# A change to a kernel

A Trainium2 kernel in Tile. Each change is traced through the code before it is run; then its result is given, and at the end why.

## The inputs

From the reference program:

~~~python
kernel_name = 'mk_adj_seq_d4_adj_128_1134f4'
~~~

The reference program's inputs, by name, type and shape:

~~~text
x: float32 [8, 2048, 128]
adj: int32 [2048, 2048]
L0_gnn_Wq: float32 [128, 128]
L0_gnn_Wk: float32 [128, 128]
L0_gnn_Wv: float32 [128, 128]
L0_gnn_Wo: float32 [128, 128]
L0_gnn_bo: float32 [128]
L0_gnn_ln1_g: float32 [128]
L0_gnn_ln1_b: float32 [128]
L0_gnn_W1: float32 [128, 256]
L0_gnn_b1: float32 [256]
L0_gnn_W2: float32 [256, 128]
L0_gnn_b2: float32 [128]
L0_gnn_ln2_g: float32 [128]
L0_gnn_ln2_b: float32 [128]
L1_gnn_Wq: float32 [128, 128]
L1_gnn_Wk: float32 [128, 128]
L1_gnn_Wv: float32 [128, 128]
L1_gnn_Wo: float32 [128, 128]
L1_gnn_bo: float32 [128]
L1_gnn_ln1_g: float32 [128]
L1_gnn_ln1_b: float32 [128]
L1_gnn_W1: float32 [128, 256]
L1_gnn_b1: float32 [256]
L1_gnn_W2: float32 [256, 128]
L1_gnn_b2: float32 [128]
L1_gnn_ln2_g: float32 [128]
L1_gnn_ln2_b: float32 [128]
L2_gnn_W: float32 [128, 128]
L2_gnn_a_src: float32 [128]
L2_gnn_a_dst: float32 [128]
L2_gnn_ln_gamma: float32 [128]
L2_gnn_ln_beta: float32 [128]
L3_gnn_W: float32 [128, 128]
L3_gnn_a_src: float32 [128]
L3_gnn_a_dst: float32 [128]
L3_gnn_ln_gamma: float32 [128]
L3_gnn_ln_beta: float32 [128]
~~~

## The kernel

This version passes the check below. Parts that the changes do not touch are left out, as marked.

~~~python
from contextlib import ExitStack
import concourse.bass as bass
import concourse.tile as tile
from concourse import mybir
from concourse.masks import make_identity
from concourse._compat import with_exitstack
F32 = mybir.dt.float32
F16 = mybir.dt.float16
BF16 = mybir.dt.bfloat16
FP8 = mybir.dt.float8e4
I32 = mybir.dt.int32
AF = mybir.ActivationFunctionType
ALU = mybir.AluOpType
AX = mybir.AxisListType
P = 128
B, N, D = 8, 2048, 128
NT = N // P
NH = 8
HD = 16
FF = 256
NEG = -1e30
CLAMP = 1e29
EPS = 1e-5
SLOPE = 0.2
NB = 8
CHUNK = 4 * NB * (D + 1)
KVB = 6
AHEAD = 3
SCALED = 2
BASE, MANY, FOLD = 28, 16, 2
CAPS = [BASE + FOLD, 23, 21, 20, 19, 18, 18, 17, 16, 16, 15, 14, 14, 13, 12, 11]
SEG = 128
BINS = 64
SUM_MIN, SUM_MAX = 1e-25, 1e30
def split(s, n):
    k = -(-s // n)
    return [s // k + (i < s % k) for i in range(k)]
def pieces(t, n):
    res, k = [], 0
    for m in split(CAPS[t] if t > 0 else BASE, n):
        res.append((k, m, False))
        k += m
    if t == 0:
        res.insert(1, (BASE, FOLD, True))
    return res
@with_exitstack
def sparse_path(ctx: ExitStack, tc: tile.TileContext, ins: dict, out: bass.AP, flag: bass.AP):
    nc = tc.nc
    const = ctx.enter_context(tc.tile_pool(name="const", bufs=1))
    work = ctx.enter_context(tc.tile_pool(name="work", bufs=2))
    small = ctx.enter_context(tc.tile_pool(name="small", bufs=2))
    dram = ctx.enter_context(tc.tile_pool(name="dram", bufs=1, space=bass.MemoryType.DRAM))
    pacc = ctx.enter_context(tc.tile_pool(name="pacc", bufs=2, space=bass.MemoryType.PSUM))
    pw = ctx.enter_context(tc.tile_pool(name="pw", bufs=1, space=bass.MemoryType.PSUM))
    pm = ctx.enter_context(tc.tile_pool(name="pm", bufs=3, space=bass.MemoryType.PSUM))
    def misc():
        return pm.tile([P, 512], F32, tag="m", name="m")
    ident = const.tile([P, P], F32, name="ident")
    make_identity(nc, ident)
    ident_bf = const.tile([P, P], BF16, name="ident_bf")
    nc.vector.tensor_copy(ident_bf, ident)
    ones_bf = const.tile([P, P], BF16, name="ones_bf")
    nc.vector.memset(ones_bf, 1.0)
    center = const.tile([P, P], F32, name="center")
    nc.vector.tensor_scalar_add(center, ident, -1.0 / P)
    onesc = const.tile([P, 1], F32, name="onesc")
    nc.vector.memset(onesc, 1.0)
    half = const.tile([P, 4], F32, name="half")
    nc.vector.memset(half, -0.5)
    spread = const.tile([P, P], F32, name="spread")
# ... lines 71 to 74 left out
    merge = const.tile([P, P], F32, name="merge")
# ... lines 76 to 79 left out
    group = const.tile([P, P // MANY], F32, name="group")
# ... lines 81 to 83 left out
    eps = const.tile([P, 1], F32, name="eps")
    nc.vector.memset(eps, (EPS / D) ** 0.5)
    iota1 = const.tile([P, N], F16, name="iota1")
    nc.gpsimd.iota(iota1, [[1, N]], base=1, channel_multiplier=0, allow_small_or_imprecise_dtypes=True)
    node = const.tile([P, NT], F32, name="node")
    nc.gpsimd.iota(node, [[P, NT]], base=0, channel_multiplier=1, allow_small_or_imprecise_dtypes=True)
    bufs = [const.tile([P, CHUNK], F32, name=f"kv{i}") for i in range(KVB)]
    turn = [-1]
    def buffer():
        turn[0] += 1
        return bufs[turn[0] % KVB]
    kept = [dram.tile([P, B * P], F32, name=f"kept{t}") for t in range(NT)]
    perm = const.tile([P, NT], I32, name="perm")
    lists = const.tile([P, sum(CAPS)], I32, name="lists")
    lmask = const.tile([P, sum(CAPS)], F32, name="lmask")
    lmask_bf = const.tile([P, sum(CAPS)], BF16, name="lmask_bf")
    first = [sum(CAPS[:t]) for t in range(NT)]
    s_own = const.tile([P, NT, B], F32, name="s_own")
    over = const.tile([P, 2, NT], F32, name="over")
    found = dram.tile([N, N // SEG * 8], F32, name="found")
    dmin = const.tile([P, 4, NT], F32, name="dmin")
    dmax = const.tile([P, 4, NT], F32, name="dmax")
    pair = pw.tile([P, 512], F32, name="pair")
    def load(name, shape, src=None):
        t = const.tile(shape, F32, name=f"w_{name}")
        nc.scalar.dma_start(t, ins[name] if src is None else src)
        return t
    spare = [0, work.tile([P, NB * 2 * D], F32, tag="rows", name="spare", bufs=1)]
    def line(n):
        if spare[0] + n > NB * 2 * D:
            spare[:] = [0, work.tile([P, B, D], F32, tag="xn", name="spare1", bufs=1)]
            spare[1] = spare[1].rearrange("p b d -> p (b d)")
        spare[0] += n
        return spare[1][:1, spare[0] - n : spare[0]]
    def row(name, n):
        t = line(n)
        nc.scalar.dma_start(t, ins[name].rearrange("p a b -> p (a b)") if n > D else ins[name])
        return t
    W = {}
# ... lines 123 to 132 left out
    for l in (2, 3):
        W[l] = {
            "h": const.tile([P, D + 2], F32, name=f"w_L{l}_h"),
# ... lines 136 to 140 left out
    last_g = const.tile([P, D], F32, name="last_g")
    last_b = const.tile([P, D], F32, name="last_b")
# ... lines 143 to 146 left out
    def parts(row, k):
        n = row.shape[-1]
        t = const.tile([P, n], BF16, name=f"parts_{k}")
        nc.vector.memset(t, 0.0)
        for i in range(3):
            h = part.bitcast(BF16)[:, :n]
            nc.vector.tensor_copy(h, row)
            nc.vector.tensor_copy(t[32 * i : 32 * i + 1, :], h)
            if i < 2:
                nc.vector.tensor_sub(row, row, h)
        return t
    def fold(w, gain, offset_col, columns):
        pr = pair
        nc.tensor.matmul(pr[:1, :columns], offset_col, w[:, :columns], start=True, stop=True)
        yield
        r = line(columns)
        nc.vector.tensor_copy(r, pr[:1, :columns])
        nc.vector.tensor_scalar_mul(w[:, :columns], w[:, :columns], gain)
        return r
    def centered(w):
        m = small.tile([P, 1], F32, tag="mean", name="mean")
        m = m[: w.shape[0], :]
        nc.vector.tensor_reduce(m, w, axis=AX.X, op=ALU.add)
        nc.vector.tensor_scalar_mul(m, m, -1.0 / D)
        nc.vector.tensor_scalar_add(w, w, m)
    def residual(gain, k):
        t = const.tile([P, P], F32, name=f"res_{k}")
        nc.vector.tensor_scalar_mul(t, center, gain)
        return t
# ... lines 176 to 221 left out
    def width(l):
        return NB * (2 * D if l < 2 else D + 1)
    tables = [dram.tile([N, width(l)], F32, name=f"table{l}") for l in range(4)]
    x_rows = ins["x_nodes"]
    def state_tile():
        return work.tile([P, B, P], F32, tag="xT", name="xT", bufs=3)
    def load_state(t):
        xT = state_tile()
        nc.sync.dma_start(xT.rearrange("p b n -> p (b n)"), kept[t])
        return xT
    def gather(l, at, dst):
        nc.gpsimd.indirect_dma_start(
            out=dst, out_offset=None, in_=tables[l][:, :],
            in_offset=bass.IndirectOffsetOnAxis(ap=lists[:, at : at + 1], axis=0),
            bounds_check=N - 1, oob_is_err=False,
        )
    def transpose4(src):
        pt = misc()
        for j in range(4):
            nc.tensor.transpose(pt[:, j * P : (j + 1) * P], src[:, j, :], ident)
        return pt.rearrange("p (b c) -> p b c", c=P)
    def fetch_state(t, box):
        x = work.tile([P, B, D], F32, tag="xn", name="xs", bufs=1)
        nc.gpsimd.indirect_dma_start(
            out=x.rearrange("p b d -> p (b d)"), out_offset=None, in_=x_rows,
            in_offset=bass.IndirectOffsetOnAxis(ap=perm[:, t : t + 1], axis=0),
        )
        box["x"] = state_tile()
        for _ in range(3):
            yield
        for i in range(0, B, 4):
            pt = transpose4(x[:, i : i + 4, :])
            yield
            nc.scalar.copy(box["x"][:, i : i + 4, :], pt)
        box["ready"] = True
        yield
    def find_lists(t):
        every = work.tile([P, N // SEG * 8], F32, tag="cand", name="cand", bufs=3)
        nc.gpsimd.indirect_dma_start(
            out=every, out_offset=None, in_=found,
            in_offset=bass.IndirectOffsetOnAxis(ap=perm[:, t : t + 1], axis=0),
        )
        for _ in range(12):
            yield
        s = CAPS[t] if t > 0 else BASE + FOLD * (P // MANY)
        rounds = s // 8 + 1
        top = small.tile([P, 48], F32, tag="top", name="top")
        for r in range(rounds):
            nc.vector.max(top[:, 8 * r : 8 * r + 8], every)
            if r + 1 < rounds:
                nc.vector.match_replace(every, top[:, 8 * r : 8 * r + 8], every, 0.0)
            if r % 3 == 2:
                yield
        nc.vector.tensor_copy(over[:, 1, t : t + 1], top[:, s : s + 1])
        if t == 0:
            few = small.tile([P, 1], F32, tag="few", name="few", bufs=1)
            nc.vector.tensor_single_scalar(few, node[:, 0:1], float(MANY), op=ALU.is_ge)
            nc.vector.scalar_tensor_tensor(
                over[:, 1, 0:1], top[:, BASE : BASE + 1], few, over[:, 1, 0:1],
                op0=ALU.mult, op1=ALU.max,
            )
            pf = misc()[:, : s - BASE]
            nc.tensor.matmul(pf, spread, top[:, BASE:s], start=True, stop=True)
            own = small.tile([P, P // MANY, FOLD], F32, tag="own", name="own", bufs=1)
            nc.vector.tensor_mul(
                own, pf.rearrange("p (g i) -> p g i", i=FOLD),
                group[:, :, None].to_broadcast([P, P // MANY, FOLD]),
            )
            s = CAPS[0]
            nc.vector.tensor_reduce(
                top[:, BASE:s], own.rearrange("p g i -> p i g"), axis=AX.X, op=ALU.add
            )
        sl = slice(first[t], first[t] + s)
        nc.vector.tensor_scalar(lmask[:, sl], top[:, :s], 0.0, NEG, op0=ALU.is_equal, op1=ALU.mult)
        nc.vector.tensor_copy(lmask_bf[:, sl], lmask[:, sl])
        far = small.tile([P, 48], F32, tag="far", name="far")
        nc.vector.tensor_scalar(
            far[:, :s], top[:, :s], 0.0, float(2 * N), op0=ALU.is_equal, op1=ALU.mult
        )
        nc.vector.scalar_tensor_tensor(
            lists[:, sl], top[:, :s], -1.0, far[:, :s], op0=ALU.add, op1=ALU.add
        )
        yield
    def reciprocal_sums(l, t, w, columns, folded):
        sums = small.tile([P, columns], F32, tag="sums", name="sums")
        n = CAPS[t] if t > 0 else BASE
        nc.vector.tensor_reduce(
            sums, w[:, :n, :].rearrange("p s c -> p c s"), axis=AX.X, op=ALU.add
        )
        if t == 0:
            ps = misc()[:, :columns]
            for i in range(FOLD):
                nc.tensor.matmul(ps, merge, folded[:, i, :], start=i == 0, stop=i == FOLD - 1)
            nc.vector.tensor_add(sums, sums, ps)
        nc.vector.tensor_reduce(dmin[:, l, t : t + 1], sums, axis=AX.X, op=ALU.min)
        nc.vector.tensor_reduce(dmax[:, l, t : t + 1], sums, axis=AX.X, op=ALU.max)
        nc.vector.reciprocal(sums, sums)
        return sums
    def normed(z, dst):
        yield
        ss = small.tile([P, 4], F32, tag="ss", name="ss", bufs=3)
# ... lines 323 to 327 left out
        rs = small.tile([P, 4], F32, tag="rs", name="rs", bufs=3)
# ... lines 329 to 333 left out
        yield
    def put_rows(l, t, rows):
        nc.gpsimd.indirect_dma_start(
            out=tables[l][:, :],
            out_offset=bass.IndirectOffsetOnAxis(ap=perm[:, t : t + 1], axis=0),
            in_=rows[:, : width(l)], in_offset=None,
        )
    def project(l, i, xT, rows, t):
        w = W[l]
        if l < 2:
            for h in range(0, 4, 2):
                pp = misc().rearrange("p (b c) -> p b c", c=2 * D)
                if w["bias"] is not None:
                    nc.tensor.matmul(
                        pp, ones_bf, w["bias"][:, None, D:].to_broadcast([P, 2, 2 * D]),
                        start=True, stop=False, skip_group_check=True,
                    )
                for j in range(2):
                    nc.tensor.matmul(
                        pp[:, j, :], xT[:, i + h + j, :], w["qkv"][:, D:],
                        start=w["bias"] is None and j == 0, stop=True, skip_group_check=True,
                    )
                yield
                at = (i + h) * 2 * D
                nc.scalar.copy(rows[:, at : at + 512], pp.rearrange("p b c -> p (b c)"))
        else:
            pp = misc().rearrange("p (b c) -> p b c", c=D)
            nc.tensor.matmul(
                pp, ones_bf, w["bias"][:, None, :D].to_broadcast([P, 4, D]),
                start=True, stop=False, skip_group_check=True,
            )
            ps = misc()[:, :8].rearrange("p (b c) -> p b c", c=2)
            for j in range(4):
                nc.tensor.matmul(
                    pp[:, j, :], xT[:, i + j, :], w["h"][:, :D],
                    start=False, stop=True, skip_group_check=True,
                )
            nc.tensor.matmul(
                ps, ones_bf, w["bias"][:, None, D:].to_broadcast([P, 4, 2]),
                start=True, stop=False, skip_group_check=True,
            )
            for j in range(4):
                nc.tensor.matmul(
                    ps[:, j, :], xT[:, i + j, :], w["h"][:, D:], start=False, stop=True,
                    skip_group_check=True,
                )
            yield
            nc.scalar.copy(rows[:, i * D : (i + 4) * D], pp.rearrange("p b c -> p (b c)"))
            nc.scalar.copy(rows[:, NB * D + i : NB * D + i + 4], ps[:, :, 0])
            nc.scalar.copy(s_own[:, t, i : i + 4], ps[:, :, 1])
    def state_done(l, t, box):
        box["halves"] = box.get("halves", 0) + 1
        if box["halves"] == 2:
            nc.sync.dma_start(kept[t], box["x"].rearrange("p b n -> p (b n)"))
            put_rows(l + 1, t, box["rows"])
    def attention_begin(l, t, box):
        wt = W[l]
        while "ready" not in box:
            yield
        xT = box["x"]
        if t == 0:
            qf = work.tile([P, NB, D], F32, tag="q", name="qf")
        box["q"] = q = work.tile([P, NB, D], F32, tag="q", name="q")
        for i in range(0, NB, 4):
            pq = misc().rearrange("p (b c) -> p b c", c=D)
            if wt["bias"] is not None:
                nc.tensor.matmul(
                    pq, ones_bf, wt["bias"][:, None, :D].to_broadcast([P, 4, D]),
                    start=True, stop=False, skip_group_check=True,
                )
            for j in range(4):
                nc.tensor.matmul(
                    pq[:, j, :], xT[:, i + j, :], wt["qkv"][:, :D],
                    start=wt["bias"] is None and j == 0, stop=True, skip_group_check=True,
                )
            yield
            nc.scalar.copy(q[:, i : i + 4, :], pq)
        box["asked"] = True
        yield
        if t == 0:
            box["qf"] = qf
            for i in range(0, NB, 4):
                pq = misc()
                nc.tensor.matmul(
                    pq, spread, q[:, i : i + 4, :].rearrange("p b d -> p (b d)"), start=True, stop=True
                )
                yield
                nc.scalar.copy(qf[:, i : i + 4, :].rearrange("p b d -> p (b d)"), pq)
            yield
    def attention_chunk(l, c):
        box, t, k, ns = c["box"], c["t"], c["k"], c["ns"]
        if k == 0:
            box["acc"] = pacc.tile([P, NB // 4, 512], F32, tag="acc", name="acc")
            box["w"] = work.tile([P, max(CAPS), NB * NH], F32, tag="w", name="w", bufs=1)
# ... lines 428 to 432 left out
        sc = small.tile([P, 2, NB * NH], F32, tag="sc", name="sc", bufs=3)
# ... lines 434 to 442 left out
        yield
        vv = kv[:, :, :, D:].rearrange("p s b (j h) -> p (s b) j h", h=NH)
        nc.vector.tensor_mul(
            vv, vv,
            w[:, k : k + ns, :].rearrange("p s (b h) -> p (s b) h", h=NH)[:, :, None, :]
            .to_broadcast([P, ns * NB, HD, NH]),
        )
        yield
        for i in range(ns):
            for j in range(NB // 4):
                nc.tensor.matmul(
                    acc[:, j, :], merge if c["folded"] else ident, kv[:, i, 4 * j : 4 * j + 4, D:],
                    start=k + i == 0, stop=c["last"] and i == ns - 1,
                )
            yield
    def sums(l, t, box):
        folded = box["w"][:, BASE:, :] if l < 2 else box.get("wf")
        box["r"] = reciprocal_sums(l, t, box["w"], NB * (NH if l < 2 else 1), folded)
    def outputs(l, t, box):
        r, acc = box["r"], box["acc"]
        box["o"] = o = work.tile([P, NB, D], F32, tag="o", name="o", bufs=1)
        if l < 2:
            nc.vector.tensor_mul(
                o.rearrange("p b (j h) -> p b j h", h=NH),
                acc.rearrange("p a (b j h) -> p (a b) j h", j=HD, h=NH),
                r.rearrange("p (b h) -> p b h", h=NH)[:, :, None, :].to_broadcast([P, NB, HD, NH]),
            )
        else:
            nc.vector.tensor_mul(
                o, acc.rearrange("p a (b c) -> p (a b) c", c=D),
                r[:, :, None].to_broadcast([P, NB, D]),
            )
        if l < 3:
            box["rows"] = work.tile([P, NB * 2 * D], F32, tag="rows", name="rows", bufs=1)
    def attention_tail(l, t, box, i):
        wt = W[l]
        xT = box["x"]
        oT = work.tile([P, 4, P], F32, tag="oT", name="oT")
        pt = transpose4(box["o"][:, i : i + 4, :])
        yield
        nc.scalar.copy(oT, pt)
        yield
        z = misc().rearrange("p (b c) -> p b c", c=D)
# ... lines 486 to 497 left out
        n1 = work.tile([P, 4, D], F32, tag="n", name="n1")
        yield from normed(z, n1)
        n1T = work.tile([P, 4, P], F32, tag="nT", name="n1T")
# ... lines 501 to 504 left out
        hT = work.tile([P, 2, 4, P], F32, tag="hT", name="hT", bufs=1)
# ... lines 506 to 532 left out
        n2 = work.tile([P, 4, D], F32, tag="n", name="n2")
        yield from normed(y, n2)
        pt = transpose4(n2)
        yield
        nc.scalar.copy(xT[:, i : i + 4, :], pt)
        yield
        yield from project(l + 1, i, xT, box["rows"], t)
        yield
        state_done(l, t, box)
    def gat_chunk(l, c):
        box, t, k, ns = c["box"], c["t"], c["k"], c["ns"]
        if k == 0:
            box["acc"] = pacc.tile([P, NB // 4, 512], F32, tag="acc", name="acc")
            at, n = (0 if t % 2 == 0 else 512 - NB * CAPS[t]), CAPS[t]
            box["w"] = pair[:, at : at + NB * n].rearrange("p (s b) -> p s b", b=NB)
        acc, w = box["acc"], box["w"]
        hs = c["buf"]
        e = misc()[:, : ns * NB].rearrange("p (s b) -> p s b", b=NB)
        at = first[t] + k
        nc.tensor.matmul(
            e, ident_bf, lmask_bf[:, at : at + ns, None].to_broadcast([P, ns, NB]),
            start=True, stop=False,
        )
        nc.tensor.matmul(
            e, spread if c["folded"] else ident, s_own[:, t, None, :].to_broadcast([P, ns, NB]),
            start=False, stop=False,
        )
        nc.tensor.matmul(e, ident, hs[:, :, NB * D :], start=False, stop=True)
        wc = w[:, k : k + ns, :]
        wa = small.tile([P, 4, NB], F32, tag="wa", name="wa")
        wb = small.tile([P, 4, NB], F32, tag="wb", name="wb")
        nc.scalar.activation(wa[:, :ns, :], e, AF.Exp)
        nc.scalar.activation(wb[:, :ns, :], e, AF.Exp, scale=SLOPE)
        yield
        nc.vector.tensor_max(wc, wa[:, :ns, :], wb[:, :ns, :])
        if c["folded"]:
            box["wf"] = small.tile([P, FOLD, NB], F32, tag="wf", name="wf", bufs=1)
            nc.vector.tensor_max(box["wf"], wa[:, :ns, :], wb[:, :ns, :])
        ws = small.tile([P, 4, SCALED], F32, tag="ws", name="ws")
        nc.vector.tensor_max(
            ws[:, :ns, :], wa[:, :ns, NB - SCALED :], wb[:, :ns, NB - SCALED :]
        )
        yield
        hv = hs[:, :, : NB * D].rearrange("p s (b c) -> p s b c", b=NB)
        nv = NB - SCALED
        nc.vector.tensor_mul(
            hv[:, :, :nv, :], hv[:, :, :nv, :], wc[:, :, :nv, None].to_broadcast([P, ns, nv, D])
        )
        for i in range(ns):
            for b in range(nv, NB):
                nc.scalar.mul(hv[:, i, b, :], hv[:, i, b, :], ws[:, i, b - nv : b - nv + 1])
        yield
        left = -(-ns // 2)
        if ns > 1:
            nc.vector.tensor_add(hv[:, : ns - left], hv[:, : ns - left], hv[:, left:ns])
        yield
        for i in range(left):
            for j in range(NB // 4):
                nc.tensor.matmul(
                    acc[:, j, :], merge if c["folded"] else ident, hv[:, i, 4 * j : 4 * j + 4, :],
                    start=k + i == 0, stop=c["last"] and i == left - 1,
                )
        yield
    def gat_tail(l, t, box, i):
        wt = W[l]
        xT = box["x"]
# ... lines 599 to 611 left out
        n2 = work.tile([P, 4, D], F32, tag="n", name="n2")
        yield from normed(y, n2)
        if l == 2:
            pt = transpose4(n2)
            yield
            nc.scalar.copy(xT[:, i : i + 4, :], pt)
            yield
            yield from project(3, i, xT, box["rows"], t)
            yield
            state_done(l, t, box)
        else:
            for _ in range(4):
                yield
# ... lines 625 to 627 left out
            nc.gpsimd.indirect_dma_start(
                out=out[i // 4],
                out_offset=bass.IndirectOffsetOnAxis(ap=perm[:, t : t + 1], axis=0),
                in_=n2.rearrange("p b d -> p (b d)"), in_offset=None,
            )
    def start():
        adj = [bufs[3 + i // 2][:, i % 2 * N : (i % 2 + 1) * N].bitcast(I32) for i in range(6)]
        xs = [bufs[0][:, i * B * D : (i + 1) * B * D] for i in range(4)]
        xTs = [bufs[1][:, i * B * D : (i + 1) * B * D] for i in range(4)]
# ... lines 637 to 639 left out
        falling = small.tile([P, BINS], F16, tag="falling", name="falling", bufs=1)
# ... lines 641 to 644 left out
        earlier = small.tile([P, P], BF16, tag="earlier", name="earlier", bufs=1)
# ... lines 646 to 648 left out
        steps = small.tile([P, NT + 1], F32, tag="steps", name="steps", bufs=1)
# ... lines 650 to 652 left out
        def load_adj(t):
            if t < NT:
                nc.sync.dma_start(adj[t % 6], ins["adj"][t * P : (t + 1) * P, :])
        def load_x(t):
            if t < NT:
                nc.sync.dma_start(xs[t % 4], x_rows[t * P : (t + 1) * P, :])
        def turned(t):
            return xTs[t % 4].rearrange("p (b n) -> p b n", n=P)
        def turn_x(t):
            if t >= NT:
                return
            xn = xs[t % 4].rearrange("p (b d) -> p b d", d=D)
            for i in range(0, B, 4):
                nc.scalar.copy(turned(t)[:, i : i + 4, :], transpose4(xn[:, i : i + 4, :]))
            load_x(t + 4)
        def first_rows(t):
            xT = turned(t)
            for i in range(0, B, 4):
                for _ in project(0, i, xT, tops[t % 2], t):
                    pass
            nc.scalar.dma_start(tables[0][t * P : (t + 1) * P, :], tops[t % 2])
        none = small.tile([P, NT], F32, tag="none", name="none", bufs=1)
        left = small.tile([P, NT], F32, tag="left", name="left", bufs=1)
        same = small.tile([P, NT, BINS], BF16, tag="same", name="same", bufs=1)
        more = small.tile([P, NT, BINS], BF16, tag="more", name="more", bufs=1)
        places = pacc.tile([P, NT, BINS], F32, tag="acc", name="places")
        hb = NT // 2
        def add(lhsT, rhs, a, b):
            for i in range(0, NT, hb):
                lo, hi = max(a, i), min(b, i + hb)
                if lo < hi:
                    nc.tensor.matmul(
                        places[:, lo:hi, :], lhsT, rhs[:, None, :].to_broadcast([P, hi - lo, BINS]),
                        start=False, stop=False, skip_group_check=True,
                    )
        nil = small.tile([P, 1], F32, tag="nil", name="nil", bufs=1)
        nc.vector.memset(nil, 0.0)
        zero = small.tile([P, BINS], BF16, tag="zero", name="zero", bufs=1)
# ... lines 691 to 696 left out
        def zeros(src, dst):
            junk = work.tile([P, src.shape[-1]], BF16, tag="o", name="junk", bufs=1)
            nc.scalar.activation(junk, src, AF.Relu, bias=onesc, scale=-1.0, accum_out=dst)
        def neighbours(t):
            val = work.tile([P, N], F16, tag="val", name="val")
# ... lines 702 to 706 left out
            cand = work.tile([P, N // SEG, 8], F32, tag="cand", name="cand", bufs=3)
# ... lines 708 to 712 left out
        def count(t):
            d = small.tile([P, 1], F32, tag="d", name="d")
            nc.vector.tensor_scalar_max(d, none[:, t : t + 1], float(N - BINS + 1))
            nc.vector.tensor_scalar(same[:, t], falling, d, None, op0=ALU.is_equal)
            nc.vector.tensor_scalar(more[:, t], falling, d, None, op0=ALU.is_gt)
            add(ones_bf, more[:, t], 0, NT)
            add(earlier, same[:, t], t, t + 1)
            add(ones_bf, same[:, t], t + 1, NT)
# ... lines 721 to 741 left out
        rank = small.tile([P, NT], F32, tag="rank", name="rank", bufs=1)
        nc.vector.tensor_reduce(rank, picked, axis=AX.X, op=ALU.add)
# ... lines 744 to 748 left out
        lo1 = small.tile([P, NT], F32, tag="lo1", name="lo1", bufs=1)
# ... lines 750 to 754 left out
        both = small.tile([P, NT, 2, NT], BF16, tag="both", name="both", bufs=1)
# ... lines 756 to 760 left out
        for t in range(NT):
            low = small.tile([P, P], BF16, tag="low", name="low", bufs=3)
# ... lines 763 to 767 left out
        part1 = small.tile([P, NT], F32, tag="part1", name="part1", bufs=1)
        nc.vector.tensor_copy(part1, pn[:, :NT])
        nc.vector.tensor_add(perm, part1, pn[:, NT : 2 * NT])
        nc.vector.scalar_tensor_tensor(
            over[:, 0, :], left, float(N - N // SEG * 8), none, op0=ALU.add, op1=ALU.subtract
        )
        for i in (3, 4, 5):
            nc.scalar.copy(bufs[i], nil.to_broadcast([P, CHUNK]))
    threads = []
    tails = []
    pace = [1.0, 0.0]
    def advance(group):
        for g in list(group):
            if next(g, 0) == 0:
                group.remove(g)
    def slot():
        advance(threads)
        pace[1] += pace[0]
        while pace[1] >= 1:
            pace[1] -= 1
            advance(tails)
    def drain():
        while threads or tails:
            advance(threads)
            advance(tails)
    def tail(l, t, box, chunks_left):
        while tails:
            advance(tails)
        stages = (28, 28, 18, 20)[l]
        pace[:] = [max(1.0, stages / (3 * max(chunks_left, 1))), 0.0]
        def rest():
            for _ in range(2 if l < 2 else 3):
                yield
            outputs(l, t, box)
            part = attention_tail if l < 2 else gat_tail
            tails.append(part(l, t, box, 0))
            tails.append(later(3, lambda: part(l, t, box, 4)))
            yield
        tails.append(rest())
    def later(n, make):
        for _ in range(n):
            yield
        yield from make()
    def layer(l):
        boxes = [{} for _ in range(NT)]
        att = l < 2
        per = 2 if att else 4
        chunks = []
# ... lines 816 to 820 left out
        def fetch(c):
            if c >= n:
                return
            c = chunks[c]
            c["buf"] = buffer()[:, : c["ns"] * width(l)].rearrange("p (s c) -> p s c", s=c["ns"])
            for i in range(c["ns"]):
                gather(l, first[c["t"]] + c["k"] + i, c["buf"][:, i])
        def state(t):
            if t < NT:
                if l == 0:
                    threads.append(fetch_state(t, boxes[t]))
                else:
                    boxes[t].update(x=load_state(t), ready=True)
        def begin(t):
            if att:
                threads.append(attention_begin(l, t, boxes[t]))
        if l == 0:
            threads.append(find_lists(0))
            state(0)
            drain()
        for i in range(AHEAD):
# ... lines 842 to 850 left out
        def go(i, times=1):
            if 0 <= i < n:
                for _ in range(times):
                    next(run[i], None)
        def is_last(i):
            return 0 <= i < n and chunks[i]["last"]
        def end(i):
            t = chunks[i]["t"]
            left = len(pieces(t + 1, per)) if t + 1 < NT else 1
            tail(l, t, chunks[i]["box"], left)
            state(t + 2)
        if not att:
            go(0)
        for i in range(n + 2):
            fetch(i + AHEAD)
            if i < n and chunks[i]["k"] == 0:
                t = chunks[i]["t"]
                if l == 0 and t + 2 < NT:
                    threads.append(find_lists(t + 2))
                if t == 0:
                    state(1)
                while att and "asked" not in chunks[i]["box"]:
                    advance(threads)
            if i + 2 < n and chunks[i + 2]["k"] == 0:
                begin(chunks[i + 2]["t"])
            if att:
                go(i - 2)
# ... lines 878 to 899 left out
        drain()
# ... lines 901 to 904 left out
    ok = small.tile([P, 4], F32, tag="ok", name="ok", bufs=1)
    nc.vector.tensor_reduce(ok[:, 0:1], dmin.rearrange("p a b -> p (a b)"), axis=AX.X, op=ALU.min)
    nc.vector.tensor_reduce(ok[:, 1:2], dmax.rearrange("p a b -> p (a b)"), axis=AX.X, op=ALU.max)
    nc.vector.tensor_reduce(ok[:, 2:3], over.rearrange("p a b -> p (a b)"), axis=AX.X, op=ALU.max)
    nc.vector.tensor_single_scalar(ok[:, 0:1], ok[:, 0:1], SUM_MIN, op=ALU.is_ge)
    nc.vector.tensor_single_scalar(ok[:, 1:2], ok[:, 1:2], SUM_MAX, op=ALU.is_le)
    nc.vector.tensor_single_scalar(ok[:, 2:3], ok[:, 2:3], 0.0, op=ALU.is_le)
    nc.vector.tensor_mul(ok[:, 0:1], ok[:, 0:1], ok[:, 1:2])
    nc.vector.tensor_mul(ok[:, 0:1], ok[:, 0:1], ok[:, 2:3])
    pk = misc()
    nc.tensor.matmul(pk[:1, :1], ok[:, 0:1], onesc, start=True, stop=True)
    bad = small.tile([1, 1], I32, tag="bad", name="bad", bufs=1)
    nc.vector.tensor_scalar(bad, pk[:1, :1], -1.0, float(P), op0=ALU.mult, op1=ALU.add)
    nc.sync.dma_start(flag, bad)
@with_exitstack
def general_path(ctx: ExitStack, tc: tile.TileContext, ins: dict, outs: list):
    nc = tc.nc
    x_in, adj = ins["x"], ins["adj"]
    B, N, D = x_in.shape
    NT = N // P
    CH = 512
    NCH = N // CH
    TPC = CH // P
    const = ctx.enter_context(tc.tile_pool(name="const", bufs=1))
    work = ctx.enter_context(tc.tile_pool(name="work", bufs=1))
    small = ctx.enter_context(tc.tile_pool(name="small", bufs=2))
    ps = ctx.enter_context(tc.tile_pool(name="ps", bufs=3, space=bass.MemoryType.PSUM))
    po = ctx.enter_context(tc.tile_pool(name="po", bufs=2, space=bass.MemoryType.PSUM))
    def big_psum():
        return ps.tile([P, 2, CH], F32, tag="s", name="s")
    ident = const.tile([P, P], F32, name="ident")
    make_identity(nc, ident)
    ident_bf = const.tile([P, P], BF16, name="ident_bf")
    nc.vector.tensor_copy(ident_bf, ident)
    ident_neg = const.tile([P, P], BF16, name="ident_neg")
    nc.vector.tensor_scalar_mul(ident_neg, ident, NEG)
    sel = const.tile([P, 4, 32], F32, name="sel")
# ... lines 942 to 945 left out
    one_col = const.tile([P, 1], F32, name="one_col")
# ... lines 947 to 949 left out
    one_row = const.tile([P, 256], F32, name="one_row")
    nc.vector.memset(one_row, 0.0)
    nc.vector.memset(one_row.rearrange("p (h r) -> p h r", r=32)[:, :, HD : HD + 1], 1.0)
    ones1 = const.tile([1, P], F32, name="ones1")
    nc.vector.memset(ones1, 1.0)
    half = const.tile([P, NT], F32, name="half")
    nc.vector.memset(half, -0.5)
    def load_x(b):
        xt = work.tile([P, NT, D], F32, tag="x", name=f"x{b}", bufs=2)
        nc.sync.dma_start(xt, x_in[b].rearrange("(t p) d -> p t d", p=P))
        return xt
    x_next = load_x(0)
    def bcast(name):
        t = const.tile([P, D], F32, name=name)
        src = ins[name]
        nc.gpsimd.dma_start(
            t, bass.AP(tensor=src.tensor, offset=src.offset, ap=[[0, P], [1, D]])
        )
        return t
    def attn_weights(l):
        w = {}
        for k in ("Wq", "Wk", "Wv"):
            t = const.tile([P, 256], F32, name=f"L{l}_{k}")
# ... lines 973 to 978 left out
        wo = const.tile([P, 2, D], F32, name=f"L{l}_Wo")
# ... lines 980 to 987 left out
        FF = ins[f"L{l}_gnn_W1"].shape[1]
        w["W1"] = const.tile([P, FF], F32, name=f"L{l}_W1")
        nc.gpsimd.dma_start(w["W1"], ins[f"L{l}_gnn_W1"])
        w["W2"] = const.tile([P, FF // P, D], F32, name=f"L{l}_W2")
# ... lines 992 to 994 left out
        w["b1"] = const.tile([P, FF // P], F32, name=f"L{l}_b1")
# ... lines 996 to 999 left out
        w["b2"] = const.tile([1, D], F32, name=f"L{l}_b2")
# ... lines 1001 to 1004 left out
    def gat_weights(l):
        w = {"W": const.tile([P, D], F32, name=f"L{l}_W")}
        nc.gpsimd.dma_start(w["W"], ins[f"L{l}_gnn_W"])
        w["a"] = const.tile([P, 2], F32, name=f"L{l}_a")
        for i, k in enumerate(("a_src", "a_dst")):
            nc.gpsimd.dma_start(w["a"][:, i : i + 1], ins[f"L{l}_gnn_{k}"][:, None])
        for k in ("ln_gamma", "ln_beta"):
            w[k] = bcast(f"L{l}_gnn_{k}")
        return w
    W = {0: attn_weights(0), 1: attn_weights(1), 2: gat_weights(2), 3: gat_weights(3)}
    mask_n = const.tile([P, NT, N], FP8, name="mask_n")
    mask_t = const.tile([P, NT, N], FP8, name="mask_t")
    for t in range(NT):
        a = work.tile([P, 2, 1024], I32, tag="qt" if t % 2 else "kt", name="adj_i")
        nc.sync.dma_start(a, adj[t * P : (t + 1) * P, :].rearrange("p (a b) -> p a b", a=2))
        m = work.tile([P, N], BF16, tag="p", name="mask_bf", bufs=6)
# ... lines 1021 to 1024 left out
        pt = ps.tile([P, NT, P], BF16, tag="s", name="mask_tp")
# ... lines 1026 to 1030 left out
    def layer_norm(xc, k, g, b):
        st = small.tile([P, k, 6], F32, tag="st", name="st")
        mv = small.tile([P, k, 2], F32, tag="mv", name="mv")
# ... lines 1034 to 1036 left out
        rs = small.tile([P, k], F32, tag="rs", name="rs")
# ... lines 1038 to 1046 left out
    def transposed(x):
        xT = work.tile([P, N], F32, tag="xT", name="xT")
        for q in range(2):
            pt = big_psum().rearrange("p a b -> p (a b)")
            for i in range(8):
                nc.tensor.transpose(pt[:, i * P : (i + 1) * P], x[:, 8 * q + i, :], ident)
            nc.any.tensor_copy(xT[:, q * 1024 : (q + 1) * 1024], pt)
        return xT
    def attention(x, w):
        xT = transposed(x)
        qT = work.tile([P, 2, N], F32, tag="qt", name="qT")
        kT = work.tile([P, 2, N], F32, tag="kt", name="kT")
        v = work.tile([P, NT, 256], F32, tag="v", name="v")
# ... lines 1060 to 1099 left out
        pm = work.tile([P, NT, NH, NCH], F32, tag="pm", name="pm")
# ... lines 1101 to 1109 left out
        nm = small.tile([P, NT, NH], F32, tag="nm", name="nm", bufs=1)
        nc.vector.tensor_reduce(nm, pm, axis=AX.X, op=ALU.max, negate=True)
        for g in range(2):
            aug = work.tile([P, NT, 4, 32], F32, tag="xT", name="aug")
# ... lines 1114 to 1126 left out
        def tail(c, oT):
            rec = work.tile([P, 2, CH], F32, tag="rec", name="rec")
            pb = big_psum()
            for g in range(2):
                nc.tensor.matmul(
                    pb[:, g, :], sel.rearrange("p a b -> p (a b)"), oT[:, g, :],
                    start=True, stop=True,
                )
            nc.vector.reciprocal(rec, pb)
            nc.vector.tensor_mul(oT, oT, rec)
            yield
            xc = x[:, c * TPC : (c + 1) * TPC, :]
            pz = po.tile([P, TPC, D], F32, tag="o", name="pz")
            for i in range(TPC):
                for g in range(2):
                    nc.tensor.matmul(
                        pz[:, i, :], oT[:, g, i * P : (i + 1) * P], w["Wo"][:, g, :],
                        start=g == 0, stop=g == 1,
                    )
            nc.vector.tensor_add(xc, xc, pz)
            layer_norm(xc, TPC, w["ln1_g"], w["ln1_b"])
            yield
            pt = po.tile([P, CH], F32, tag="o", name="pt")
            for i in range(TPC):
                nc.tensor.transpose(pt[:, i * P : (i + 1) * P], xc[:, i, :], ident)
            x1T = work.tile([P, CH], F32, tag="x1T", name="x1T")
            nc.vector.tensor_copy(x1T, pt)
            yield
            ph = big_psum()
            hT = work.tile([P, 2, CH], F32, tag="hT", name="hT")
            for f in range(2):
                nc.tensor.matmul(
                    ph[:, f, :], w["W1"][:, f * P : (f + 1) * P], x1T, start=True, stop=True
                )
                nc.vector.tensor_scalar(
                    hT[:, f, :], ph[:, f, :], w["b1"][:, f : f + 1], 0.0,
                    op0=ALU.add, op1=ALU.max,
                )
            yield
            py = po.tile([P, TPC, D], F32, tag="o", name="py")
            for i in range(TPC):
                for f in range(2):
                    nc.tensor.matmul(
                        py[:, i, :], hT[:, f, i * P : (i + 1) * P], w["W2"][:, f, :],
                        start=f == 0, stop=False,
                    )
                nc.tensor.matmul(py[:, i, :], ones1, w["b2"], start=False, stop=True)
            nc.vector.tensor_add(xc, xc, py)
            layer_norm(xc, TPC, w["ln2_g"], w["ln2_b"])
        def times_v(acc, g, mt, pr):
            for j in range(4):
                nc.tensor.matmul(
                    acc[32 * j : 32 * j + 32, :],
                    v[:, mt, g * P + 32 * j : g * P + 32 * j + 32], pr[j // 2][:, j % 2, :],
                    start=mt == 0, stop=mt == NT - 1, tile_position=(0, 32 * j),
                )
        ending = None
        late = None
        for c in range(NCH):
            oT = work.tile([P, 2, CH], F32, tag="oT", name="oT", bufs=2)
            for g in range(2):
                acc = po.tile([P, CH], F32, tag="o", name="acc")
                for mt in range(NT):
                    tiles = scores(kT, qT, mt * P, c * CH, g, mask_t[:, mt, c * CH : (c + 1) * CH])
                    pr = []
                    for i in range(2):
                        e = work.tile([P, 2, CH], F32, tag="p", name="e", bufs=6)
# ... lines 1194 to 1209 left out
    def gat(x, w):
        xT = transposed(x)
        pair = work.tile([P, 2, N], F32, tag="qt", name="hT_row")
        rows = work.tile([P, 2, N], F32, tag="kt", name="rows")
        h = work.tile([P, NT, D + 1], F32, tag="v", name="h")
# ... lines 1215 to 1232 left out
        s = small.tile([P, 2, NT], F32, tag="s_col", name="s_col")
        pp = po.tile([P, NT, 2], F32, tag="o", name="ps_col")
# ... lines 1235 to 1239 left out
        def as_row(dst, col):
            for q in range(2):
                pr = big_psum().rearrange("p a b -> p (a b)")
                for i in range(8):
                    t = 8 * q + i
                    nc.tensor.transpose(
                        pr[:, i * P : (i + 1) * P], col[:, t : t + 1].to_broadcast([P, P]), ident
                    )
                nc.any.tensor_copy(dst[:, q * 1024 : (q + 1) * 1024], pr)
        as_row(row_s, s[:, 1, :])
        mj = small.tile([P, NT, 2], F32, tag="mj", name="mj", bufs=1)
        for t in range(NT):
            for q in range(2):
                sl = slice(q * 1024, (q + 1) * 1024)
                z = work.tile([P, 1024], F32, tag="p", name="z", bufs=6)
# ... lines 1255 to 1258 left out
        m = small.tile([P, NT], F32, tag="m", name="m", bufs=1)
        nc.vector.tensor_reduce(m, mj, axis=AX.X, op=ALU.max)
        nc.vector.tensor_scalar_max(m, m, -CLAMP)
        nc.vector.tensor_add(m, m, s[:, 0, :])
        lm = small.tile([P, NT], F32, tag="lm", name="lm", bufs=1)
        nc.vector.scalar_tensor_tensor(lm, m, SLOPE, m, op0=ALU.mult, op1=ALU.max)
        ca = small.tile([P, NT], F32, tag="ca", name="ca", bufs=1)
        nc.vector.tensor_sub(ca, s[:, 0, :], lm)
        cb = small.tile([P, NT], F32, tag="cb", name="cb", bufs=1)
# ... lines 1268 to 1272 left out
        s02 = small.tile([P, NT], F32, tag="s02", name="s02")
        nc.vector.tensor_scalar_mul(s02, s[:, 1, :], SLOPE)
        HW = 1024
        for q in range(N // HW):
            sl = slice(q * HW, (q + 1) * HW)
            acc = [big_psum().rearrange("p a (b c) -> p a b c", b=2) for _ in range(2)]
            for mt in range(NT):
                e = work.tile([P, HW], F32, tag="p", name="eb", bufs=6)
# ... lines 1281 to 1296 left out
            for k in range(2):
                a = acc[k].rearrange("p a b c -> p (a b) c")
                r = small.tile([P, 4], F32, tag="r", name="r")
# ... lines 1300 to 1318 left out
_ATTN = ("Wq", "Wk", "Wv", "Wo", "bo", "ln1_g", "ln1_b", "W1", "b1", "W2", "b2", "ln2_g", "ln2_b")
_GAT = ("W", "a_src", "a_dst", "ln_gamma", "ln_beta")
_INS = (
# ... lines 1322 to 1331 left out
        def heads_last(m):
            return m.reshape(D, NH, HD).transpose(0, 2, 1).reshape(D, D)
# ... lines 1334 to 1346 left out
def kernel(**inputs):
# ... lines 1348 to 1353 left out
    for name, a in laid.items():
        arrays[f"in_{name}_dram"] = a
        aps[name] = nc.dram_tensor(
            f"in_{name}_dram", a.shape, mybir.dt.from_np(a.dtype), kind="ExternalInput"
        ).ap()
    outs = [
        nc.dram_tensor(f"out_{i}_dram", [N, 4 * D], F32, kind="ExternalOutput").ap()
        for i in range(B // 4)
    ]
    with tile.TileContext(nc) as tc:
        with tc.tile_pool(name="flag", bufs=1, space=bass.MemoryType.DRAM) as fp:
            flag = fp.tile([1, 1], I32, name="flag")
# ... lines 1366 to 1372 left out
    return np.ascontiguousarray(np.concatenate(halves, axis=0))
~~~

## The check

Each version is built for the chip and then run in the instruction-level simulator with its race detector on. The run must end, and the outputs must be finite and agree with the reference within bounds. A version can fail by a data race, a semaphore race, a deadlock, NaN or inf, wrong values, a read of memory that it has not written, or a refusal by the build. The simulator fills memory that was never written with NaN and refuses most reads of bytes that still belong to an earlier tile. Tile gives a tile its slot at its first write; tiles of one tag take their slots in the order in which the code first writes them, while other ready work may be reordered; a deadlock over slots is found when the kernel is built.

## Change 1, to the kernel above

~~~diff
--- before.py
+++ after.py
@@ -302,6 +302,13 @@
             lists[:, sl], top[:, :s], -1.0, far[:, :s], op0=ALU.add, op1=ALU.add
         )
         yield
+    def folded_sums(w, box):
+        columns = w.shape[-1]
+        ps = misc()[:, :columns]
+        for i in range(FOLD):
+            nc.tensor.matmul(ps, merge, w[:, i, :], start=i == 0, stop=i == FOLD - 1)
+        box["folded"] = small.tile([P, columns], F32, tag="folded", name="folded", bufs=1)
+        nc.scalar.copy(box["folded"], ps)
     def reciprocal_sums(l, t, w, columns, folded):
         sums = small.tile([P, columns], F32, tag="sums", name="sums")
         n = CAPS[t] if t > 0 else BASE
@@ -309,10 +316,7 @@
             sums, w[:, :n, :].rearrange("p s c -> p c s"), axis=AX.X, op=ALU.add
         )
         if t == 0:
-            ps = misc()[:, :columns]
-            for i in range(FOLD):
-                nc.tensor.matmul(ps, merge, folded[:, i, :], start=i == 0, stop=i == FOLD - 1)
-            nc.vector.tensor_add(sums, sums, ps)
+            nc.vector.tensor_add(sums, sums, folded)
         nc.vector.tensor_reduce(dmin[:, l, t : t + 1], sums, axis=AX.X, op=ALU.min)
         nc.vector.tensor_reduce(dmax[:, l, t : t + 1], sums, axis=AX.X, op=ALU.max)
         nc.vector.reciprocal(sums, sums)
@@ -384,8 +388,10 @@
     def state_done(l, t, box):
         box["halves"] = box.get("halves", 0) + 1
         if box["halves"] == 2:
-            nc.sync.dma_start(kept[t], box["x"].rearrange("p b n -> p (b n)"))
-            put_rows(l + 1, t, box["rows"])
+            if l < 3:
+                nc.sync.dma_start(kept[t], box["x"].rearrange("p b n -> p (b n)"))
+                put_rows(l + 1, t, box["rows"])
+            box["state"](t + 3)
     def attention_begin(l, t, box):
         wt = W[l]
         while "ready" not in box:
@@ -448,6 +454,8 @@
             .to_broadcast([P, ns * NB, HD, NH]),
         )
         yield
+        if c["folded"]:
+            folded_sums(w[:, BASE:, :], box)
         for i in range(ns):
             for j in range(NB // 4):
                 nc.tensor.matmul(
@@ -456,8 +464,7 @@
                 )
             yield
     def sums(l, t, box):
-        folded = box["w"][:, BASE:, :] if l < 2 else box.get("wf")
-        box["r"] = reciprocal_sums(l, t, box["w"], NB * (NH if l < 2 else 1), folded)
+        box["r"] = reciprocal_sums(l, t, box["w"], NB * (NH if l < 2 else 1), box.get("folded"))
     def outputs(l, t, box):
         r, acc = box["r"], box["acc"]
         box["o"] = o = work.tile([P, NB, D], F32, tag="o", name="o", bufs=1)
@@ -472,8 +479,10 @@
                 o, acc.rearrange("p a (b c) -> p (a b) c", c=D),
                 r[:, :, None].to_broadcast([P, NB, D]),
             )
-        if l < 3:
+    def rows_of(box):
+        if "rows" not in box:
             box["rows"] = work.tile([P, NB * 2 * D], F32, tag="rows", name="rows", bufs=1)
+        return box["rows"]
     def attention_tail(l, t, box, i):
         wt = W[l]
         xT = box["x"]
@@ -536,7 +545,7 @@
         yield
         nc.scalar.copy(xT[:, i : i + 4, :], pt)
         yield
-        yield from project(l + 1, i, xT, box["rows"], t)
+        yield from project(l + 1, i, xT, rows_of(box), t)
         yield
         state_done(l, t, box)
     def gat_chunk(l, c):
@@ -559,8 +568,8 @@
         )
         nc.tensor.matmul(e, ident, hs[:, :, NB * D :], start=False, stop=True)
         wc = w[:, k : k + ns, :]
-        wa = small.tile([P, 4, NB], F32, tag="wa", name="wa")
-        wb = small.tile([P, 4, NB], F32, tag="wb", name="wb")
+        wa = small.tile([P, 4, NB], F32, tag="wa", name="wa", bufs=3)
+        wb = small.tile([P, 4, NB], F32, tag="wb", name="wb", bufs=3)
         nc.scalar.activation(wa[:, :ns, :], e, AF.Exp)
         nc.scalar.activation(wb[:, :ns, :], e, AF.Exp, scale=SLOPE)
         yield
@@ -568,7 +577,7 @@
         if c["folded"]:
             box["wf"] = small.tile([P, FOLD, NB], F32, tag="wf", name="wf", bufs=1)
             nc.vector.tensor_max(box["wf"], wa[:, :ns, :], wb[:, :ns, :])
-        ws = small.tile([P, 4, SCALED], F32, tag="ws", name="ws")
+        ws = small.tile([P, 4, SCALED], F32, tag="ws", name="ws", bufs=3)
         nc.vector.tensor_max(
             ws[:, :ns, :], wa[:, :ns, NB - SCALED :], wb[:, :ns, NB - SCALED :]
         )
@@ -586,6 +595,8 @@
         if ns > 1:
             nc.vector.tensor_add(hv[:, : ns - left], hv[:, : ns - left], hv[:, left:ns])
         yield
+        if c["folded"]:
+            folded_sums(box["wf"], box)
         for i in range(left):
             for j in range(NB // 4):
                 nc.tensor.matmul(
@@ -616,7 +627,7 @@
             yield
             nc.scalar.copy(xT[:, i : i + 4, :], pt)
             yield
-            yield from project(3, i, xT, box["rows"], t)
+            yield from project(3, i, xT, rows_of(box), t)
             yield
             state_done(l, t, box)
         else:
@@ -630,6 +641,7 @@
                 out_offset=bass.IndirectOffsetOnAxis(ap=perm[:, t : t + 1], axis=0),
                 in_=n2.rearrange("p b d -> p (b d)"), in_offset=None,
             )
+            state_done(l, t, box)
     def start():
         adj = [bufs[3 + i // 2][:, i % 2 * N : (i % 2 + 1) * N].bitcast(I32) for i in range(6)]
         xs = [bufs[0][:, i * B * D : (i + 1) * B * D] for i in range(4)]
@@ -773,28 +785,35 @@
         )
         for i in (3, 4, 5):
             nc.scalar.copy(bufs[i], nil.to_broadcast([P, CHUNK]))
+    def verdict():
+        ok = small.tile([P, 4], F32, tag="ok", name="ok", bufs=1)
+        nc.vector.tensor_reduce(ok[:, 0:1], dmin.rearrange("p a b -> p (a b)"), axis=AX.X, op=ALU.min)
+        nc.vector.tensor_reduce(ok[:, 1:2], dmax.rearrange("p a b -> p (a b)"), axis=AX.X, op=ALU.max)
+        nc.vector.tensor_reduce(ok[:, 2:3], over.rearrange("p a b -> p (a b)"), axis=AX.X, op=ALU.max)
+        nc.vector.tensor_single_scalar(ok[:, 0:1], ok[:, 0:1], SUM_MIN, op=ALU.is_ge)
+        nc.vector.tensor_single_scalar(ok[:, 1:2], ok[:, 1:2], SUM_MAX, op=ALU.is_le)
+        nc.vector.tensor_single_scalar(ok[:, 2:3], ok[:, 2:3], 0.0, op=ALU.is_le)
+        nc.vector.tensor_mul(ok[:, 0:1], ok[:, 0:1], ok[:, 1:2])
+        nc.vector.tensor_mul(ok[:, 0:1], ok[:, 0:1], ok[:, 2:3])
+        pk = misc()
+        nc.tensor.matmul(pk[:1, :1], ok[:, 0:1], onesc, start=True, stop=True)
+        bad = small.tile([1, 1], I32, tag="bad", name="bad", bufs=1)
+        nc.vector.tensor_scalar(bad, pk[:1, :1], -1.0, float(P), op0=ALU.mult, op1=ALU.add)
+        nc.sync.dma_start(flag, bad)
     threads = []
     tails = []
-    pace = [1.0, 0.0]
     def advance(group):
         for g in list(group):
             if next(g, 0) == 0:
                 group.remove(g)
     def slot():
         advance(threads)
-        pace[1] += pace[0]
-        while pace[1] >= 1:
-            pace[1] -= 1
-            advance(tails)
+        advance(tails)
     def drain():
         while threads or tails:
             advance(threads)
             advance(tails)
-    def tail(l, t, box, chunks_left):
-        while tails:
-            advance(tails)
-        stages = (28, 28, 18, 20)[l]
-        pace[:] = [max(1.0, stages / (3 * max(chunks_left, 1))), 0.0]
+    def tail(l, t, box):
         def rest():
             for _ in range(2 if l < 2 else 3):
                 yield
@@ -831,6 +850,8 @@
                     threads.append(fetch_state(t, boxes[t]))
                 else:
                     boxes[t].update(x=load_state(t), ready=True)
+        for box in boxes:
+            box["state"] = state
         def begin(t):
             if att:
                 threads.append(attention_begin(l, t, boxes[t]))
@@ -856,9 +877,7 @@
             return 0 <= i < n and chunks[i]["last"]
         def end(i):
             t = chunks[i]["t"]
-            left = len(pieces(t + 1, per)) if t + 1 < NT else 1
-            tail(l, t, chunks[i]["box"], left)
-            state(t + 2)
+            tail(l, t, chunks[i]["box"])
         if not att:
             go(0)
         for i in range(n + 2):
@@ -869,6 +888,7 @@
                     threads.append(find_lists(t + 2))
                 if t == 0:
                     state(1)
+                    threads.append(later(12, lambda: state(2) or iter(())))
                 while att and "asked" not in chunks[i]["box"]:
                     advance(threads)
             if i + 2 < n and chunks[i + 2]["k"] == 0:
@@ -897,25 +917,13 @@
                 if is_last(i - 2):
                     end(i - 2)
                 slot()
+        if l == 3:
+            verdict()
         drain()
     with tc.manual_schedule():
         start()
         for l in range(4):
             layer(l)
-    ok = small.tile([P, 4], F32, tag="ok", name="ok", bufs=1)
-    nc.vector.tensor_reduce(ok[:, 0:1], dmin.rearrange("p a b -> p (a b)"), axis=AX.X, op=ALU.min)
-    nc.vector.tensor_reduce(ok[:, 1:2], dmax.rearrange("p a b -> p (a b)"), axis=AX.X, op=ALU.max)
-    nc.vector.tensor_reduce(ok[:, 2:3], over.rearrange("p a b -> p (a b)"), axis=AX.X, op=ALU.max)
-    nc.vector.tensor_single_scalar(ok[:, 0:1], ok[:, 0:1], SUM_MIN, op=ALU.is_ge)
-    nc.vector.tensor_single_scalar(ok[:, 1:2], ok[:, 1:2], SUM_MAX, op=ALU.is_le)
-    nc.vector.tensor_single_scalar(ok[:, 2:3], ok[:, 2:3], 0.0, op=ALU.is_le)
-    nc.vector.tensor_mul(ok[:, 0:1], ok[:, 0:1], ok[:, 1:2])
-    nc.vector.tensor_mul(ok[:, 0:1], ok[:, 0:1], ok[:, 2:3])
-    pk = misc()
-    nc.tensor.matmul(pk[:1, :1], ok[:, 0:1], onesc, start=True, stop=True)
-    bad = small.tile([1, 1], I32, tag="bad", name="bad", bufs=1)
-    nc.vector.tensor_scalar(bad, pk[:1, :1], -1.0, float(P), op0=ALU.mult, op1=ALU.add)
-    nc.sync.dma_start(flag, bad)
 @with_exitstack
 def general_path(ctx: ExitStack, tc: tile.TileContext, ins: dict, outs: list):
     nc = tc.nc
~~~

### Trace

1. The diff, in order.
   - `folded_sums`: new. It takes a `misc()` PSUM tile (tag "m", 3 slots), runs FOLD=2 matmuls with `merge`, and makes a ScalarE copy into a new tag "folded", bufs=1.
   - `reciprocal_sums`: its own matmuls are gone; it adds the SBUF `folded` tile.
   - `state_done`: guarded by `l < 3`, then calls `box["state"](t + 3)`.
   - `attention_chunk`, `gat_chunk`: call `folded_sums` in the folded chunk. `wa`, `wb`, `ws` go from 2 to 3 slots.
   - `outputs`/`rows_of`: "rows" is now made at the first `project`.
   - `gat_tail`, layer 3: calls `state_done`.
   - `verdict`: the closing checks, moved before the last `drain()`.
   - `pace` and `while tails` are removed; `state(t + 2)` leaves `end`; `later(12, ...)` issues `state(2)`.

2. Folded sums, attention. Tile 0 pieces with n=2 are 14 pieces covering 28, and `res.insert(1, (BASE, FOLD, True))` puts the folded piece second. `max(CAPS)` is 30, so `w[:, BASE:, :]` is [128, 2, 64], and `w[:, i, :]` is a 64-column rhs. PSUM use is 256 bytes, in one bank. Are rows 28 and 29 written before the matmul? The lines that write them are left out, but the `tensor_mul` just above the call already reads `w[:, k : k + ns, :]` with k=28, ns=2. The bytes are the ones the old code read at `sums`, and Tile orders PE after the writer.

3. Folded sums, gat. `wf` is [128, 2, 8], written by `tensor_max(box["wf"], ...)` two yields earlier, so columns is 8. `reciprocal_sums` has `sums` [128, 8] and `folded` [128, 8]; the shapes agree. The folded chunk is second of 8, so `box["folded"]` exists before `sums` for tile 0. For t > 0 `box.get("folded")` is None and the `t == 0` branch does not touch it. Tag "folded" is written once a layer, and its reader in layer l comes before the write of layer l+1.

4. Operands. `nc.scalar.copy(box["folded"], ps)` reads fp32 PSUM and writes SBUF, which ScalarE may do. The group uses `start=i == 0`, `stop=i == FOLD - 1` in a tile of its own, so its clear of written-bits reaches no other group's bank. Growth in SBUF is 256 bytes for "folded" plus 128+128+32 for the third slots; the total cannot be formed from the printed lines.

5. States. xT has 3 slots. First writes are states 0, 1, 2, then t+3 when the second half of tile t is done. Does the write of xT(t+3) find xT(t) free? `state_done` runs after the last visible read of xT, the `kept[t]` store and `project`; all of those are emitted before `load_state(t + 3)`, so the release has its accessors earlier in order. In layer 3, `state_done` follows the output scatter. `kept[t + 3]` was written a layer earlier, and only tile t's own `kept[t]` is stored in the same layer.

6. Can the loop `while att and "asked" not in chunks[i]["box"]: advance(threads)` spin for ever? It does not advance `tails`, so state(t+3) must have been called by then. The removed formula says three slots a chunk (the loop body is partly left out). `end(t)` comes one chunk into tile t+1. The tightest case is tile 15: tiles 13 and 14 have 7 and 6 chunks, 39 slots, less 3, gives 36. The removed table gives 28 stages for an attention tail. So state(15) is called about eight slots before it is needed, and the thread loop finishes the rest. For tile 3 the margin is larger: tiles 1 and 2 have 12 and 11 chunks.

7. Gat, same question: `xT = box["x"]` would raise if state(t+3) were late. By the removed table, tail(t) takes 18 or 20 advances. Three tiles of at least 3 chunks give 27 slots before tail(t+3) begins, plus 3 idle yields. The key is there.

8. `later(12, lambda: state(2) or iter(()))`: state returns None, so `yield from iter(())` ends at once. Twelve thread advances let `fetch_state` of tile 1 (three idle yields, then two pairs) finish reading "xn" (one slot) before tile 2's gather writes it.

9. Single-slot tags with overlapping tails. "o": outputs(t) is at advance 3 or 4, and outputs(t+1) at least 9 (gat) or 18 (attention) later; part 4 of tile t starts about 4 after outputs. In `attention_tail` "o" is read in the first step; in `gat_tail` the read is left out. "rows": `rows_of` delays only the `work.tile` call to `project`, where the first write already was. Parts of one tile lie 3 advances apart and tiles at least 9, so part 0 of tile t+1 reaches `project` after part 4 of tile t has issued `put_rows`, given the two or so steps between. "hT" keeps its order by the same offsets.

10. PSUM tag "m" is the tight one, since a tail part holds a misc tile across a yield and gat's `project` holds two (`pp`, `ps`). Can a fourth be asked for while three are held? The visible end of `gat_tail` with 18 stages suggests about 11 steps a part. For 12-slot tiles part 0 of t+1 starts at advance 17, where part 4 of t is already copying `pp` and `ps` out. For the 9-slot tiles 14 and 15, part 4 projects at about 16, while part 0 of t+1 holds one: three held. `e` in `gat_chunk` would be a fourth only if a chunk starts while those three are held.

11. That phase can be compared with the old code. At pace 1, part 0 projected at about 13 with part 4 in flight three steps behind, and 13 and 16 are the same phase of three slots. If the old arrangement fit, the new one meets the same phase. The order of `go` calls is left out, so this stays a likelihood. Attention chunks show no misc tile other than the folded one; three parts overlap only around the 18-slot tiles, one tile each.

12. `verdict()` before `drain()`. `over` is written in `start` and layer 0. `dmin` and `dmax` are written in `reciprocal_sums`; `rest()` calls only `outputs`, so `sums` sits in the loop over `range(n + 2)` (call left out), which ends before `verdict`. All 64 columns are then written. `pk` is read in the next instruction, so it is held briefly.

13. Weighing. No printed line gives a wrong value, an unwritten read or a missing order; Tile still makes the waits. The riskiest access is the fourth misc tile under overlapping gat tails, which would be a slot deadlock at build; step 11's phase argument speaks against it without proving it. The thread loop of step 6 closes by about eight slots. The forecast is a pass, with deadlock as the main alternative.

Verdict before the run: it passes the check (chance of passing: 68 in 100).

### Result

The version passed the check. It also gave the right result on a Trainium2 chip.

## Why change 1 passed

A near version deadlocked:

~~~text
DeadlockException: Deadlock detected!
Tile xT_10632 (needed by I-10633, InstDMACopy from kernel.py::230) is waiting for a slot of tag 'xT' (without tag= or offset=, a tile's tag is its name) of pool 'work' (bufs=3); all of that tag's slots are held by xT_10300, xT_9596, xT_9951.
If the tiles on a line above must be live at the same time, raise bufs= for their tag or give some of them another tag.
  line 1366, in kernel: with tile.TileContext(nc) as tc:
~~~

From that version to this one:

~~~diff
--- before.py
+++ after.py
@@ -389,6 +389,8 @@
         box["halves"] = box.get("halves", 0) + 1
         if box["halves"] == 2:
-            nc.sync.dma_start(kept[t], box["x"].rearrange("p b n -> p (b n)"))
-            put_rows(l + 1, t, box["rows"])
+            if l < 3:
+                nc.sync.dma_start(kept[t], box["x"].rearrange("p b n -> p (b n)"))
+                put_rows(l + 1, t, box["rows"])
+            box["state"](t + 3)
     def attention_begin(l, t, box):
         wt = W[l]
@@ -640,4 +642,5 @@
                 in_=n2.rearrange("p b d -> p (b d)"), in_offset=None,
             )
+            state_done(l, t, box)
     def start():
         adj = [bufs[3 + i // 2][:, i % 2 * N : (i % 2 + 1) * N].bitcast(I32) for i in range(6)]
@@ -848,4 +851,6 @@
                 else:
                     boxes[t].update(x=load_state(t), ready=True)
+        for box in boxes:
+            box["state"] = state
         def begin(t):
             if att:
@@ -874,5 +879,4 @@
             t = chunks[i]["t"]
             tail(l, t, chunks[i]["box"])
-            state(t + 2)
         if not att:
             go(0)
@@ -885,4 +889,5 @@
                 if t == 0:
                     state(1)
+                    threads.append(later(12, lambda: state(2) or iter(())))
                 while att and "asked" not in chunks[i]["box"]:
                     advance(threads)
~~~

Tag "xT" has `bufs=3`, so a fourth state can be written only after one of the three held states is released. The change removes `while tails: advance(tails)`, which emptied the earlier tails when `tail` was called. Under that loop, when `end` reached `state(t + 2)`, tile t-1 was finished and its slot could go.

The near version has dropped the loop but still calls `state(t + 2)` in `end`. There tile t-1's tail may still owe accesses to xT, such as the `nc.scalar.copy(xT[:, i : i + 4, :], pt)` writes, `project` and the `kept[t]` store. Tiles t-1, t and t+1 then hold all three slots. Its message says this: xT_10632, needed by I-10633, an InstDMACopy, finds every slot held. The writer is likely the DMA in `load_state`, since `fetch_state` fills xT with ScalarE copies; which tiles the three holders are is likely as above, not named.

The passing version issues `box["state"](t + 3)` from `state_done`, on the second half, after the visible accesses of tile t's xT. The fourth state is thus written only behind the releasing accesses. `gat_tail` calls it in layer 3 too, and `later(12, ...)` supplies state 2, which no tile precedes by three. The rule is the slot count in the code, together with the message.

The trace in hindsight. The forecast was right. Step 5 decided it: it asked whether xT(t) is free before xT(t+3) is written and closed it with `state_done`, the lines the near run turns on. Step 13 nevertheless named "the fourth misc tile" as riskiest; the run shown broke on xT.

Step 3 is false in "two yields earlier": three yields lie between the write of `wf` and `folded_sums`, after the `ws` maximum, after the scaling and after the `tensor_add`.

Step 11 is false in "one tile each" for layer 1: there `attention_tail` calls `project` with layer 2, whose else branch holds both `pp` and `ps` across a yield.

Steps 6, 9, 10 and 11 rested on step counts of partly left-out tails and on the left-out `go` order; step 12 rested on the unseen call of `sums`. The result settles that tag "m" causes no deadlock and that state(t+3) arrives in time.

To carry over. When, in a `manual_schedule`, a change removes a loop that finished earlier work before the next tile was requested, count the live tiles of each tag at the request, and check that the slot it needs is not one that only a later instruction on the same engine frees.
